# A change to a kernel

A Trainium2 kernel in Tile for eight cores. Each change is traced through the code before it is run; then its result is given, and at the end why.

## The inputs

From the reference program:

~~~python
kernel_name = 'mk_macaron_d1_jaxref_r8_70bdfe'
~~~

The reference program's inputs, by name, type and shape, before any split over the cores:

~~~text
L0_attn_x: bfloat16 [8, 512, 128]
L0_attn_wq: bfloat16 [128, 128]
L0_attn_wk: bfloat16 [128, 128]
L0_attn_wv: bfloat16 [128, 128]
L0_attn_wo: bfloat16 [128, 128]
L0_attn_norm1_w: bfloat16 [128]
L0_attn_norm2_w: bfloat16 [128]
L0_attn_w1: bfloat16 [512, 128]
L0_attn_w2: bfloat16 [128, 512]
L0_attn_w3: bfloat16 [512, 128]
L0_ffn_w1_w: bfloat16 [512, 128]
L0_ffn_w1_s: bfloat16 [512]
L0_ffn_w2_w: bfloat16 [512, 128]
L0_ffn_w2_s: bfloat16 [512]
L0_ffn_h1_w: bfloat16 [512, 512]
L0_ffn_h1_s: bfloat16 [512]
L0_ffn_h2_w: bfloat16 [512, 512]
L0_ffn_h2_s: bfloat16 [512]
L0_ffn_w3_w: bfloat16 [128, 512]
L0_ffn_w3_s: bfloat16 [128]
~~~

## The kernel

This version passes the check below.

~~~python
from contextlib import ExitStack
import ml_dtypes
import numpy as np
import concourse.bass as bass
from concourse import mybir
F32 = mybir.dt.float32
BF = mybir.dt.bfloat16
ACT = mybir.ActivationFunctionType
ALU = mybir.AluOpType
AX = mybir.AxisListType
PSUM = bass.MemoryType.PSUM
ET = mybir.EngineType
EPS = 1e-5
RANKS = ("core_a", "core_b", "hbm")
SCALE = float(1.0 / np.sqrt(8.0))
BIG = 1e25
NOK = 8191.5
BOOST = 0
GROUPS = [(0, 1), (2,), (3,)]
def input_shard_spec():
    rows = (RANKS, None)
    spec = {"L0_attn_x": (RANKS, None, None)}
    for k in ("attn_wq", "attn_wk", "attn_wv", "attn_wo", "attn_w1", "attn_w2", "attn_w3", "ffn_h1_w", "ffn_h2_w", "ffn_w3_w"):
        spec["L0_" + k] = rows
    for k in ("ffn_h1_s", "ffn_h2_s", "ffn_w3_s"):
        spec["L0_" + k] = (RANKS,)
    return spec
def _const_table():
    p = np.arange(128)
    dk = p % 8
    pos = np.arange(512, dtype=np.float64)
    ang = pos[None, :] / np.power(10000.0, 2.0 * (dk // 2) / 8.0)[:, None]
    cos = np.cos(ang)
    sin = np.sin(ang) * np.where(dk % 2 == 0, -1.0, 1.0)[:, None]
    jm = ((p // 8) % 4)[:, None] == np.repeat(np.arange(4), 128)[None, :]
    return np.concatenate([cos, sin, jm], axis=1).astype(np.float32).astype(ml_dtypes.bfloat16)
class Op:
    def __init__(self, eng, cost, fn, deps, ps, at, lat, boost):
        self.eng, self.cost, self.fn, self.deps, self.ps = eng, cost, fn, deps, ps
        self.at, self.lat, self.boost = at, lat, boost
        self.start = None
class PTile:
    def __init__(self, cls, shape, dt):
        self.cls, self.shape, self.dt, self.users, self.left = cls, shape, dt, 0, 0
        self.slot = self.tile = None
    def __getitem__(self, k):
        return self.tile[k]
class Plan:
    FREE = {"PE": 9280.0, "ACT": 10300.0, "DVE": 8850.0, "POOL": 9900.0}
    def __init__(self, slots):
        self.ops, self.slots, self.chain = [], slots, set()
    def follow(self, a, b):
        if b not in [a] and a not in b.deps:
            b.deps.append(a)
            self.chain.add((a, b))
    def op(self, eng, cost, fn, deps=(), ps=(), at=0.0, lat=0.0, boost=0.0):
        flat = []
        def walk(d):
            if isinstance(d, Op):
                flat.append(d)
            elif d is not None:
                for e in d:
                    walk(e)
        walk(deps)
        o = Op(eng, cost, fn, flat, list(ps), at, lat, boost)
        for t in ps:
            t.users += 1
        self.ops.append(o)
        return o
    def gap(self, a, b):
        if (a, b) in self.chain:
            return 0
        if a.lat:
            return a.lat
        if a.eng == b.eng:
            return {"PE": 0, "ACT": 0, "DVE": 127, "POOL": 60}[a.eng]
        return 200 if a.eng == "PE" else 150
    def order(self, window=120.0):
        ops = self.ops
        succ = {id(o): [] for o in ops}
        for o in ops:
            for d in o.deps:
                succ[id(d)].append(o)
        for o in reversed(ops):
            o.prio = o.cost + o.boost + max([self.gap(o, s) + s.prio for s in succ[id(o)]], default=0)
        free = dict(self.FREE)
        slot_free = {c: [0.0] * n for c, n in self.slots.items()}
        for o in ops:
            o.nd = len({id(d) for d in o.deps})
            for t in o.ps:
                t.left = t.users
        ready = [o for o in ops if o.nd == 0]
        seq = []
        while ready:
            best = {}
            for o in ready:
                est = max([free[o.eng], o.at] + [d.start + d.cost + self.gap(d, o) for d in o.deps])
                ok = True
                for t in o.ps:
                    if t.slot is None:
                        fr = [f for f in slot_free[t.cls] if f is not None]
                        if not fr:
                            ok = False
                        else:
                            est = max(est, min(fr) + 150)
                if ok:
                    best.setdefault(o.eng, []).append((est, o))
            assert best, "no op can get its PSUM slot"
            eng = min(best, key=lambda e: min(x[0] for x in best[e]))
            t0 = min(x[0] for x in best[eng])
            est, o = max((x for x in best[eng] if x[0] <= t0 + window), key=lambda x: x[1].prio)
            o.start = est
            free[eng] = est + o.cost
            for t in o.ps:
                if t.slot is None:
                    i = min((i for i, f in enumerate(slot_free[t.cls]) if f is not None), key=lambda i: slot_free[t.cls][i])
                    slot_free[t.cls][i] = None
                    t.slot = i
                t.left -= 1
                if t.left == 0:
                    slot_free[t.cls][t.slot] = est + o.cost
            ready.remove(o)
            seq.append(o)
            for s in succ[id(o)]:
                s.nd_seen = getattr(s, "nd_seen", set())
                s.nd_seen.add(id(o))
                if len(s.nd_seen) == s.nd and s.start is None and s not in ready:
                    ready.append(s)
        assert len(seq) == len(ops)
        return sorted(seq, key=lambda o: o.start)
def kernel(tc, ins, outs):
    nc = tc.nc
    I = {k[3:]: v[tuple(slice(None) for _ in v.shape)] for k, v in ins.items()}
    out = outs[0][:, :, :]
    ctab_d = nc.inline_tensor(_const_table(), name="ctab")
    NS, NM = 2, 3
    with ExitStack() as stack:
        sb = stack.enter_context(tc.tile_pool(name="sb", bufs=1))
        psp = stack.enter_context(tc.tile_pool(name="ps", bufs=1, space=PSUM))
        plan = Plan({"s": NS, "m": NM})
        op = plan.op
        uid = [0]
        def sbt(shape, dt, name="t"):
            uid[0] += 1
            return sb.tile(shape, dt, name=f"{name}_{uid[0]}")
        def ptile(cls, shape, dt=F32):
            return PTile(cls, shape, dt)
        def load(key, shape, ap, eng):
            t = sbt(shape, BF, key)
            eng.dma_start(out=t[:], in_=ap)
            return t
        def rows4(key, eng):
            return load(key, [128, 4, I[key].shape[1]], I[key].rearrange("(p c) d -> p c d", c=4), eng)
        def vec(key, c, eng):
            return load(key, [I[key].shape[0] // c, c], I[key].rearrange("(p c) -> p c", c=c), eng)
        def plain(key, eng):
            return load(key, list(I[key].shape), I[key], eng)
        dum = sbt([128, 512], BF, "dum")
        nc.vector.memset(dum[:], 0.0)
        ident = sbt([128, 128], BF, "ident")
        nc.vector.memset(ident[:], 1.0)
        neghalf = sbt([128, 4], F32, "neghalf")
        nc.vector.memset(neghalf[:], -0.5)
        onec = sbt([128, 1], BF, "onec")
        nc.vector.memset(onec[:], 1.0)
        tiny = sbt([128, 2], F32, "tiny")
        nc.vector.memset(tiny[:], 0.0)
        nc.gpsimd.affine_select(out=ident[:], in_=ident[:], compare_op=ALU.is_equal, fill=0.0, base=0, pattern=[[1, 128]], channel_multiplier=-1)
        xb = sbt([128, 4, 128], BF, "xb")
        def load_x(g):
            nc.sync.dma_start(out=xb[:, 2 * g : 2 * g + 2, :], in_=I["attn_x"][0, 256 * g : 256 * g + 256].rearrange("(t p) d -> p t d", p=128))
        load_x(0)
        fw1 = rows4("ffn_w1_w", nc.scalar)
        fh1 = plain("ffn_h1_w", nc.gpsimd)
        s1b = vec("ffn_w1_s", 4, nc.sync)
        fw2 = rows4("ffn_w2_w", nc.scalar)
        s2b = vec("ffn_w2_s", 4, nc.sync)
        t1b = vec("ffn_h1_s", 1, nc.gpsimd)
        load_x(1)
        fh2 = plain("ffn_h2_w", nc.sync)
        gw1 = plain("attn_w1", nc.sync)
        gw3 = plain("attn_w3", nc.sync)
        fw3 = plain("ffn_w3_w", nc.sync)
        gw2 = plain("attn_w2", nc.sync)
        aw = sbt([16, 4, 128], BF, "aw")
        for i, k in enumerate(("wq", "wk", "wv", "wo")):
            nc.sync.dma_start(out=aw[:, i, :], in_=I["attn_" + k])
        ctab = sbt([128, 1536], BF, "ctab_sb")
        cosT, sinT = ctab[:, 0:512], ctab[:, 512:1024]
        jmask = ctab[:, 1024:1536].rearrange("p (j q) -> p j q", j=4)
        AR = ACT
        def act(n, fn, deps, ps=(), sbuf=False, **kw):
            return op("ACT", (95 if sbuf else 55) + 0.833 * n, fn, deps, ps, **kw)
        def dve(cost, fn, deps, ps=(), **kw):
            return op("DVE", cost, fn, deps, ps, **kw)
        def pe(cols, fn, deps, ps=(), **kw):
            return op("PE", sum(max(c * 0.513, 27) for c in cols), fn, deps, ps, **kw)
        def pool(cost, fn, deps, **kw):
            return op("POOL", cost, fn, deps, **kw)
        def preload(fn, deps):
            return op("ACT", 1380, lambda: nc.scalar.activation(tiny[:, 1:2], tiny[:, 0:1], fn), deps, boost=500)
        def T_blocks(blocks, deps, cls="m"):
            pt = ptile(cls, [128, len(blocks), 128], BF)
            def fn():
                for i, b in enumerate(blocks):
                    nc.tensor.transpose(pt[:, i, :], in_=b, identity=ident[:])
            return pt, pe([128] * len(blocks), fn, deps, [pt])
        def copy_to(eng, dst, pt, src, n, deps):
            if eng == "ACT":
                return act(n, lambda: nc.scalar.copy(dst, src()), deps, [pt])
            return dve(65 + n / 1.92, lambda: nc.vector.tensor_copy(dst, src()), deps, [pt])
        def stats_ops(src, dep):
            r = []
            for s, d in zip(src, dep):
                st, mv = sbt([128, 6], F32, "st"), sbt([128, 2], F32, "mv")
                a = dve(202, lambda s=s, st=st: nc.vector.bn_stats(st[:], s), [d])
                r.append((mv, dve(75, lambda st=st, mv=mv: nc.vector.bn_aggr(mv[:], st[:]), [a])))
            return r
        def pow_op(v, n, deps, **kw):
            r = sbt([128, n], F32, "r")
            return r, pool(345 + 160 * n, lambda: nc.gpsimd.tensor_tensor(r[:], v[:], neghalf[:, 0:n], op=ALU.pow), deps, **kw)
        def ln_r(sts, a, b):
            n = len(sts)
            ve = sbt([128, n], F32, "ve")
            o = []
            for i, (mv, d) in enumerate(sts):
                o.append(dve(70, lambda i=i, mv=mv: nc.vector.tensor_scalar(ve[:, i : i + 1], mv[:, 1:2], a, b, op0=ALU.mult, op1=ALU.add), [d]))
            return pow_op(ve, n, o)
        def ln_apply(src, sts, r, ro, bf_src=False):
            n = len(src)
            xn = sbt([128, n, 128], BF, "xn")
            o = []
            for i in range(n):
                o.append(
                    dve(
                        225 if bf_src else 256,
                        lambda i=i: nc.vector.tensor_scalar(xn[:, i, :], src[i], sts[i][0][:, 0:1], r[:, i : i + 1], op0=ALU.subtract, op1=ALU.mult),
                        [ro, sts[i][1]],
                    )
                )
            return xn, o
        def to_T(xn, o, dst, eng):
            n = len(o)
            pt, t = T_blocks([xn[:, i, :] for i in range(n)], o)
            return copy_to(eng, dst, pt, lambda: pt[:].rearrange("p a b -> p (a b)"), 128 * n, [t])
        def flat(ap):
            return ap.rearrange("p c w -> p (c w)")
        def gate_mm(wa, wb, xT, W, c0, cols, cls, deps):
            nch = cols // W
            p = ptile(cls, [128, 2, 512 if cls == "s" else cols], F32)
            def fn():
                for a, w in enumerate((wa, wb)):
                    for c in range(nch):
                        nc.tensor.matmul(p[:, a, c * W : c * W + W], lhsT=w(c0 + c), rhs=xT, start=True, stop=True)
            return p, pe([W] * (2 * nch), fn, deps, [p])
        def gated_silu(wa, wb, xT, dst, W, deps, load):
            o, s_ = [], []
            for c0 in range(0, 4, 512 // W):
                p, m = gate_mm(wa, wb, xT, W, c0, 512, "s", deps)
                sl = sbt([128, 512], BF, "sl")
                a = act(512, lambda p=p, sl=sl: nc.scalar.activation(sl[:], p[:, 0, :], ACT.Silu), [m, load], [p])
                s_.append(a)
                o.append(dve(602, lambda p=p, sl=sl, c0=c0: nc.vector.tensor_tensor(flat(dst[:, c0 : c0 + 512 // W, :]), p[:, 1, :], sl[:], op=ALU.mult), [a], [p]))
            return o, s_
        def gated_tanh(wa, wb, xT, dst, W, deps, load, cols, cls):
            o = []
            for c0 in range(0, 4, cols // W):
                p, m = gate_mm(wa, wb, xT, W, c0, cols, cls, deps)
                th, u = sbt([128, cols], F32, "th"), sbt([128, cols], F32, "u")
                a = act(cols, lambda p=p, th=th: nc.scalar.activation(th[:], p[:, 0, 0:cols], ACT.Tanh, scale=0.5), [m, load], [p])
                b = dve(
                    65 + cols / 0.96,
                    lambda p=p, th=th, u=u: nc.vector.scalar_tensor_tensor(u[:], th[:], 1.0, p[:, 0, 0:cols], op0=ALU.add, op1=ALU.mult),
                    [a],
                    [p],
                )
                o.append(
                    dve(
                        65 + cols / 0.96,
                        lambda p=p, u=u, c0=c0: nc.vector.tensor_tensor(flat(dst[:, c0 : c0 + cols // W, :]), u[:], p[:, 1, 0:cols], op=ALU.mult),
                        [b],
                        [p],
                    )
                )
            return o
        def hidden(wT, src, dst, W, deps, load, scale, cls="m"):
            o = []
            for c0 in range(0, 4, 512 // W):
                p = ptile(cls, [128, 512] if cls == "m" else [128, 2, 512], F32)
                def view(p=p):
                    return p[:, :] if cls == "m" else p[:, 0, :]
                def fn(c0=c0, view=view):
                    for c in range(512 // W):
                        for k in range(4):
                            nc.tensor.matmul(view()[:, c * W : c * W + W], lhsT=wT(k, c0 + c), rhs=src[:, k, :], start=(k == 0), stop=(k == 3))
                m = pe([W] * (2048 // W), fn, deps, [p])
                o.append(
                    act(512, lambda c0=c0, view=view: nc.scalar.activation(flat(dst[:, c0 : c0 + 512 // W, :]), view(), ACT.Gelu, scale=scale), [m, load], [p])
                )
            return o
        def down(a, wT, n, deps):
            r = []
            for t in range(n):
                p = ptile("m", [128, 128], F32)
                def fn(t=t, p=p):
                    for k in range(4):
                        nc.tensor.matmul(p[:, :], lhsT=a[:, k, t * 128 : t * 128 + 128], rhs=wT(k), start=(k == 0), stop=(k == 3))
                r.append((p, pe([128] * 4, fn, deps, [p])))
            return r
        w1T, w2T = sbt([128, 4, 128], BF, "w1T"), sbt([128, 4, 128], BF, "w2T")
        GW = ((64, 4), (64, 6), (16, 14))
        my = [sbt([128, m, n], BF, f"my{i}") for i, (m, n) in enumerate(GW)]
        ev = [sbt([128, 8, m * n], BF, f"ev{i}") for i, (m, n) in enumerate(GW)]
        full = [e[:].rearrange("p r (o c) -> p (r o) c", c=n) for e, (m, n) in zip(ev, GW)]
        def h1T(k, c):
            return full[0][:, 128 * c : 128 * c + 128, k]
        def h2T(k, c):
            return full[1][:, 128 * c : 128 * c + 128, k]
        def g1T(c):
            return full[1][:, 128 * c : 128 * c + 128, 4]
        def g3T(c):
            return full[1][:, 128 * c : 128 * c + 128, 5]
        def w3T(k):
            return full[2][:, :, k]
        def g2T(k):
            return full[2][:, :, 4 + k]
        woT = full[2][:, :, 8]
        awT = [full[2][:, :, 9 + i] for i in range(5)]
        def fw1T(c):
            return w1T[:, c, :]
        def fw2T(c):
            return w2T[:, c, :]
        cc1 = {}
        def send(i, deps, lat):
            def fn():
                cc = cc1["cc"]
                cc.remote_dma_broadcast_einops(ev[i][:], my[i][:].rearrange("p o c -> p (o c)"), remote_sem=cc.sems[i], repeat="R p f -> S p R f")
                cc.wait_inc(cc.sems[i], 16, acquire=[ev[i][:]])
            o = pool(120, fn, deps, lat=lat, boost=300)
            o.send = 1
            return o
        load_silu = preload(ACT.Silu, [])
        xs = [xb[:, t, :] for t in range(4)]
        d_x = [op("DVE", 0, None, [], at=a) for a in ()]
        sts0 = []
        for t in range(4):
            st, mv = sbt([128, 6], F32, "st"), sbt([128, 2], F32, "mv")
            a = dve(202, lambda t=t, st=st: nc.vector.bn_stats(st[:], xs[t]), [], at=11080 if t < 2 else 12950)
            sts0.append((mv, dve(75, lambda st=st, mv=mv: nc.vector.bn_aggr(mv[:], st[:]), [a])))
        ws1, ws2 = sbt([128, 4, 128], BF, "ws1"), sbt([128, 4, 128], BF, "ws2")
        s2f = sbt([128, 4], F32, "s2f")
        o_ws1 = dve(602, lambda: nc.vector.tensor_tensor(ws1[:], fw1[:], s1b[:].unsqueeze(2).to_broadcast([128, 4, 128]), op=ALU.mult), [], at=12000)
        o_s2f = act(4, lambda: nc.scalar.copy(s2f[:], s2b[:]), [load_silu], at=12350)
        o_ws2 = [act(238, lambda c=c: nc.scalar.mul(ws2[:, c, :], fw2[:, c, :], s2f[:, c : c + 1]), [o_s2f], sbuf=False) for c in range(3)]
        o_ws2.append(dve(163, lambda: nc.vector.tensor_scalar(ws2[:, 3, :], fw2[:, 3, :], s2f[:, 3:4], None, op0=ALU.mult), [o_s2f]))
        pt1, o = T_blocks([ws1[:, c, :] for c in range(4)], [o_ws1])
        o_w1T = copy_to("ACT", w1T[:], pt1, lambda: pt1[:], 512, [o])
        pt2, o = T_blocks([ws2[:, c, :] for c in range(4)], [o_ws2])
        o_w2T = copy_to("DVE", w2T[:], pt2, lambda: pt2[:], 512, [o])
        o_w12 = [o_w1T, o_w2T]
        def small_T(pt, o, blk):
            n = blk.shape[0]
            nc.tensor.transpose(pt[:, o : o + n], in_=blk, identity=ident[0:n, 0:n])
        fh1s = sbt([64, 512], BF, "fh1s")
        o = dve(263, lambda: nc.vector.tensor_scalar(fh1s[:], fh1[:], t1b[:], None, op0=ALU.mult), [], at=12950)
        pth1 = ptile("m", [128, 256], BF)
        def fn():
            for k in range(4):
                small_T(pth1, 64 * k, fh1s[:].rearrange("p (i k) -> p k i", k=4)[:, k, :])
        o = pe([64] * 4, fn, [o], [pth1])
        o = dve(331, lambda: nc.vector.tensor_copy(my[0][:].rearrange("p o c -> p c o"), pth1[:].rearrange("p (c o) -> p c o", c=4)), [o], [pth1], boost=1000)
        o_h1 = send(0, [o], 2600)
        late = {}
        def late_loads():
            late["t2"] = vec("ffn_h2_s", 1, nc.gpsimd)
            late["n2"] = vec("attn_norm2_w", 1, nc.gpsimd)
            late["s3"] = vec("ffn_w3_s", 1, nc.gpsimd)
            late["n1"] = vec("attn_norm1_w", 1, nc.gpsimd)
        rr = []
        for g in range(2):
            rr.append(ln_r(sts0[2 * g : 2 * g + 2], 1.0, EPS))
        o_ll = pool(2100, late_loads, [rr[0][1]])
        o_ll2 = o_ll
        xT = [sbt([128, 256], BF, "xT") for _ in range(2)]
        o_xT = []
        for g in range(2):
            src = xs[2 * g : 2 * g + 2]
            xn, o = ln_apply(src, sts0[2 * g : 2 * g + 2], rr[g][0], rr[g][1], True)
            o_xT.append(to_T(xn, o, xT[g][:], "ACT"))
        fh2s = sbt([64, 512], BF, "fh2s")
        n2f = sbt([128, 1], F32, "n2f")
        o = dve(263, lambda: nc.vector.tensor_scalar(fh2s[:], fh2[:], late["t2"][:], None, op0=ALU.mult), [o_ll], at=14500)
        o_n2 = act(2, lambda: nc.scalar.copy(n2f[:], late["n2"][:]), [o_ll], at=15500, sbuf=True)
        pth2 = ptile("m", [128, 384], BF)
        def fn():
            for k in range(4):
                small_T(pth2, 64 * k, fh2s[:, 128 * k : 128 * k + 128])
            small_T(pth2, 256, gw1[:])
            small_T(pth2, 320, gw3[:])
        o = pe([64] * 6, fn, [o], [pth2])
        m1 = my[1][:].rearrange("p o c -> p c o")
        def pv6():
            return pth2[:].rearrange("p (c o) -> p c o", c=6)
        oa = act(256, lambda: nc.scalar.copy(m1[:, 0:4], pv6()[:, 0:4]), [o], [pth2])
        ob = act(240, lambda: nc.scalar.mul(m1[:, 4:6], pv6()[:, 4:6], n2f[:]), [o, o_n2], [pth2])
        o_h2 = send(1, [oa, ob], 3600)
        o_g13 = o_h2
        vaug = sbt([128, 4, 16, 9], BF, "vaug")
        o_va = pool(508, lambda: nc.gpsimd.memset(vaug[:], 1.0), [o_h1])
        x1 = [sbt([128, 2, 128], F32, "x1") for _ in range(2)]
        h0 = [sbt([128, 4, 256], BF, "h0") for _ in range(2)]
        a1 = [sbt([128, 4, 256], BF, "a1") for _ in range(2)]
        a2 = [sbt([128, 4, 256], BF, "a2") for _ in range(2)]
        o_h0, silus = [], []
        for g in range(2):
            o, s_ = gated_silu(fw1T, fw2T, xT[g][:], h0[g], 256, [o_xT[g], o_w12], load_silu)
            o_h0.append(o)
            silus += s_
        load_gelu = preload(ACT.Gelu, silus)
        def ctab_load():
            nc.vector.memset(ctab[:, 0:2], 0.0)
            nc.sync.dma_start(out=ctab[:], in_=ctab_d[:, :])
        o_ctab = dve(65, ctab_load, [o_h0[1]], lat=5000)
        fw3s = sbt([16, 512], BF, "fw3s")
        o = dve(263, lambda: nc.vector.tensor_scalar(fw3s[:], fw3[:], late["s3"][:], 0.5, op0=ALU.mult, op1=ALU.mult), [o_ll2], at=17500)
        p3 = ptile("m", [128, 192], BF)
        def fn():
            for k in range(4):
                small_T(p3, 16 * k, fw3s[:, 128 * k : 128 * k + 128])
                small_T(p3, 64 + 16 * k, gw2[:, 128 * k : 128 * k + 128])
            for i, j in enumerate((3, 0, 1, 2)):
                small_T(p3, 128 + 16 * i, aw[:, j, :])
        o = pe([32] * 12, fn, [o], [p3], at=18500)
        m2 = my[2][:].rearrange("p o c -> p c o")
        def pv12():
            return p3[:].rearrange("p (c o) -> p c o", c=12)
        oc = [
            dve(150, lambda: nc.vector.tensor_copy(m2[:, 0:4], pv12()[:, 0:4]), [o], [p3]),
            dve(150, lambda: nc.vector.tensor_scalar(m2[:, 4:8], pv12()[:, 4:8], 0.5, None, op0=ALU.mult), [o], [p3]),
            dve(90, lambda: nc.vector.tensor_copy(m2[:, 8:9], pv12()[:, 8:9]), [o], [p3]),
            dve(175, lambda: nc.vector.tensor_scalar(m2[:, 9:12], pv12()[:, 9:12], late["n1"][:], None, op0=ALU.mult), [o], [p3]),
        ]
        for t in range(2):
            oc.append(
                dve(
                    142,
                    lambda t=t: nc.vector.tensor_scalar(
                        m2[:, 12:14].rearrange("p c (m t) -> p c m t", t=2)[:, :, :, t],
                        pv12()[:, 9:11].rearrange("p c (m t) -> p c m t", t=2)[:, :, :, 1 - t],
                        late["n1"][:],
                        None,
                        op0=ALU.mult,
                    ),
                    [o],
                    [p3],
                )
            )
        o_w3 = send(2, oc, 2800)
        gelus1, o_x1 = [], []
        for g in range(2):
            oa1 = hidden(h1T, h0[g], a1[g], 256, [o_h0[g], o_h1], load_gelu, 1.0)
            oa2 = hidden(h2T, a1[g], a2[g], 256, [oa1, o_h2], load_gelu, 1.0)
            gelus1 += oa1 + oa2
            for t, (p, m) in enumerate(down(a2[g], w3T, 2, [oa2, o_w3])):
                o_x1.append(dve(202, lambda g=g, t=t, p=p: nc.vector.tensor_tensor(x1[g][:, t, :], p[:, :], xs[2 * g + t], op=ALU.add), [m], [p]))
        load_exp = preload(ACT.Exp, gelus1)
        zz = [sbt([128, 2, 128], F32, "zz") for _ in range(2)]
        hT = sbt([128, 512], BF, "hT")
        qm = sbt([128, 4, 512], BF, "qm")
        qk = [sbt([128, 2, 128], BF, "qk") for _ in range(4)]
        cn = sbt([128, 4, 16, 8], BF, "cn")
        o_q, o_k, o_v, o_z, sts1 = [], [], [], [], []
        for t in range(4):
            x1t = x1[t // 2][:, t % 2, :]
            sl = slice(128 * t, 128 * t + 128)
            st = stats_ops([x1t], [o_x1[t]])
            r, ro = ln_r(st, 1.0 + EPS, EPS * EPS)
            hn, o = ln_apply([x1t], st, r, ro)
            o_hT = to_T(hn, o, hT[:, sl], "DVE")
            pa, pb = ptile("m", [128, 2, 128], F32), ptile("m", [128, 2, 128], F32)
            mm = []
            for p, off in ((pa, 0), (pb, 3)):
                def fn(p=p, off=off, sl=sl):
                    for i in range(2):
                        nc.tensor.matmul(p[:, i, :], lhsT=awT[off + i], rhs=hT[:, sl], start=True, stop=True)
                mm.append(pe([128] * 2, fn, [o_hT, o_w3], [p]))
            t1, t2 = sbt([128, 2, 128], BF, "t1"), sbt([128, 2, 128], BF, "t2")
            a = dve(335, lambda t1=t1, pa=pa, sl=sl: nc.vector.tensor_tensor(t1[:], pa[:, :, :], cosT[:, sl].unsqueeze(1).to_broadcast([128, 2, 128]), op=ALU.mult), [mm[0], o_ctab], [pa])
            b = dve(335, lambda t2=t2, pb=pb, sl=sl: nc.vector.tensor_tensor(t2[:], pb[:, :, :], sinT[:, sl].unsqueeze(1).to_broadcast([128, 2, 128]), op=ALU.mult), [mm[1], o_ctab], [pb])
            c = dve(202, lambda t=t, t1=t1, t2=t2: nc.vector.tensor_tensor(qk[t][:], t1[:], t2[:], op=ALU.add), [a, b])
            o_k.append(c)
            o_q.append(
                dve(
                    335,
                    lambda t=t, sl=sl: nc.vector.tensor_tensor(qm[:, :, sl], qk[t][:, 0, :].unsqueeze(1).to_broadcast([128, 4, 128]), jmask, op=ALU.mult),
                    [c],
                )
            )
            pv = ptile("m", [128, 16, 8], F32)
            m = pe([128], lambda pv=pv, sl=sl: nc.tensor.matmul(pv[:, :, :], lhsT=hT[:, sl], rhs=awT[2], start=True, stop=True), [o_hT, o_w3], [pv])
            o_v.append(dve(198, lambda t=t, pv=pv: nc.vector.tensor_copy(vaug[:, t, :, 0:8], pv[:, :, :]), [m, o_va], [pv]))
            rz, rzo = ln_r(st, 1.0, EPS)
            o_z.append(
                dve(
                    256,
                    lambda t=t, x1t=x1t, st=st, rz=rz: nc.vector.tensor_scalar(
                        zz[t // 2][:, t % 2, :], x1t, st[0][0][:, 0:1], rz[:, 0:1], op0=ALU.subtract, op1=ALU.mult
                    ),
                    [rzo],
                )
            )
        exps, o_cn, o_rc = [], [], []
        rca = sbt([128, 4, 16, 1], F32, "rca")
        prs = {}
        for qb in range(4):
            cx = ptile("m", [128, 16, 9], F32)
            avs = []
            for gp in range(2):
                eo = []
                for kb in [qb, *range(qb)]:
                    s = ptile("s", [128, 2, 512], F32)
                    def fn(s=s, qb=qb, gp=gp, kb=kb):
                        for gi in range(2):
                            r0 = 32 * (2 * gp + gi)
                            nc.tensor.matmul(
                                s[:, gi, :],
                                lhsT=qk[kb][r0 : r0 + 32, 1, :],
                                rhs=qm[r0 : r0 + 32, :, qb * 128 : qb * 128 + 128],
                                start=True,
                                stop=True,
                                tile_position=(r0, 0),
                            )
                    m = op("PE", 370, fn, [o_q[qb], o_k[kb], o_k[qb]], [s])
                    pr = sbt([128, 2, 512], BF, "pr")
                    prs[(qb, gp, kb)] = pr
                    e = act(1024, lambda pr=pr, s=s: nc.scalar.activation(pr[:], s[:, :, :], ACT.Exp, scale=SCALE), [m, load_exp], [s])
                    if exps:
                        plan.follow(exps[-1], e)
                    exps.append(e)
                    if kb == qb:
                        def fn(pr=pr):
                            v = pr[:].rearrange("p g (n w) -> p (g n) w", w=128)
                            nc.gpsimd.affine_select(out=v, in_=v, compare_op=ALU.is_ge, fill=0.0, base=0, pattern=[[0, 8], [1, 128]], channel_multiplier=-1)
                        e = pool(1033, fn, [e])
                    eo.append(e)
                def fn(qb=qb, gp=gp, cx=cx):
                    for gi in range(2):
                        for j in range(4):
                            h = 4 * (2 * gp + gi) + j
                            for kb in range(qb + 1):
                                nc.tensor.matmul(
                                    cx[:, h, :], lhsT=prs[(qb, gp, kb)][:, gi, j * 128 : j * 128 + 128], rhs=vaug[:, kb, h, :], start=(kb == 0), stop=(kb == qb)
                                )
                avs.append(pe([9] * (8 * (qb + 1)), fn, [eo, o_v[: qb + 1]], [cx]))
            rc = rca[:, qb]
            a = dve(165, lambda cx=cx, rc=rc: nc.vector.reciprocal(rc, cx[:, :, 8:9]), avs, [cx])
            o_rc.append(a)
            o_cn.append(
                dve(202, lambda cx=cx, rc=rc, qb=qb: nc.vector.tensor_tensor(cn[:, qb], cx[:, :, 0:8], rc.to_broadcast([128, 16, 8]), op=ALU.mult), [a], [cx])
            )
        load_gelu2 = preload(ACT.Gelu, exps)
        okl, okc = sbt([128, 64], BF, "okl"), sbt([128, 1], BF, "okc")
        okb = sbt([128, 64], BF, "okb")
        flag = sbt([1, 1], mybir.dt.int32, "flag")
        rc64 = rca[:].rearrange("p t h o -> p (t h o)")
        nok = ptile("m", [1, 1], F32)
        o = dve(100, lambda: nc.vector.tensor_scalar(okl[:], rc64, BIG, None, op0=ALU.is_le), o_rc)
        o = dve(135, lambda: nc.vector.scalar_tensor_tensor(okb[:], rc64, 1.0 / BIG, okl[:], op0=ALU.is_ge, op1=ALU.mult), [o])
        def cfn():
            with nc.allow_low_precision("a count up to 64"):
                nc.vector.reduce_sum(okc[:], okb[:], axis=AX.X)
        o = dve(130, cfn, [o])
        o = pe([1], lambda: nc.tensor.matmul(nok[:, :], lhsT=okc[:], rhs=onec[:], start=True, stop=True), [o], [nok])
        o = dve(70, lambda: nc.vector.tensor_scalar(flag[:], nok[:, :], NOK, None, op0=ALU.is_lt), [o], [nok])
        o_guard = pool(100, None, [o])
        o_guard.send = 3
        def true_max_attention(bank):
            bank_b = bank[:].bitcast(BF)
            sc, pf, pT = sbt([128, 512], F32, "sc"), sbt([128, 512], BF, "pf"), sbt([128, 4, 128], BF, "pT")
            mx, r1 = sbt([128, 1], F32, "mx"), sbt([128, 1], F32, "r1")
            hmask, qh = sbt([128, 16], F32, "hmask"), sbt([128, 128], BF, "qh")
            nc.vector.reduce_sum(hmask[:], ident[:].rearrange("p (h d) -> p h d", d=8), axis=AX.X)
            with tc.For_i(0, 16) as h:
                for qb in range(4):
                    n = 128 * (qb + 1)
                    nc.vector.tensor_scalar(qh[:], qk[qb][:, 0, :], hmask[:, bass.ds(h, 1)], None, op0=ALU.mult)
                    for kb in range(qb + 1):
                        nc.tensor.matmul(bank[:, 128 * kb : 128 * kb + 128], lhsT=qh[:], rhs=qk[kb][:, 1, :], start=True, stop=True)
                    nc.vector.tensor_copy(sc[:, 0:n], bank[:, 0:n])
                    dg = sc[:, n - 128 : n]
                    nc.gpsimd.affine_select(out=dg, in_=dg, compare_op=ALU.is_ge, fill=-1e38, base=0, pattern=[[-1, 128]], channel_multiplier=1)
                    nc.vector.reduce_max(mx[:], sc[:, 0:n], axis=AX.X)
                    nc.vector.tensor_scalar(mx[:], mx[:], -SCALE, None, op0=ALU.mult)
                    nc.scalar.activation(pf[:, 0:n], sc[:, 0:n], ACT.Exp, scale=SCALE, bias=mx[:])
                    for kb in range(qb + 1):
                        nc.tensor.transpose(bank_b[:, 128 * kb : 128 * kb + 128], in_=pf[:, 128 * kb : 128 * kb + 128], identity=ident[:])
                    nc.vector.tensor_copy(pT[:, 0 : qb + 1].rearrange("p k q -> p (k q)"), bank_b[:, 0:n])
                    for kb in range(qb + 1):
                        rhs = vaug[:, kb, bass.ds(h, 1), :].rearrange("p h d -> p (h d)")
                        nc.tensor.matmul(bank[:, 0:9], lhsT=pT[:, kb, :], rhs=rhs, start=(kb == 0), stop=(kb == qb))
                    nc.vector.reciprocal(r1[:], bank[:, 8:9])
                    ch = cn[:, qb, bass.ds(h, 1), :].rearrange("p h d -> p (h d)")
                    nc.vector.tensor_scalar(ch, bank[:, 0:8], r1[:], None, op0=ALU.mult)
        sends = []
        cc2 = {}
        every = [sbt([128, 8, 128 * len(tl)], BF, "every") for tl in GROUPS]
        def post(gi, tl):
            n, W = len(tl), 128 * len(tl)
            lastg = gi == len(GROUPS) - 1
            ev_eng = "ACT" if lastg else "DVE"
            cols, cls = (512, "s") if lastg else (256, "m")
            xh = [x1[t // 2][:, t % 2, :] for t in tl]
            zh = [zz[t // 2][:, t % 2, :] for t in tl]
            y, zx, x2 = (sbt([128, n, 128], F32, nm) for nm in ("y", "zx", "x2"))
            yT, xT2 = sbt([128, W], BF, "yT"), sbt([128, W], BF, "xT2")
            f, g0, b1, b2 = (sbt([128, 4, W], BF, nm) for nm in ("f", "g0", "b1", "b2"))
            x3 = sbt([128, n, 128], BF, "x3")
            cT = sbt([128, n, 128], BF, "cT")
            o_y, o_zx = [], []
            for i, t in enumerate(tl):
                pt, o = T_blocks([cn[:, t].rearrange("p h d -> p (h d)")], [o_cn[t]])
                o = copy_to(ev_eng, cT[:, i, :], pt, lambda pt=pt: pt[:, 0, :], 128, [o])
                po = ptile("m", [128, 128], F32)
                o = pe([128], lambda i=i, po=po: nc.tensor.matmul(po[:, :], lhsT=cT[:, i, :], rhs=woT, start=True, stop=True), [o], [po])
                o_y.append(dve(202, lambda i=i, po=po: nc.vector.tensor_tensor(y[:, i, :], po[:, :], zh[i], op=ALU.add), [o, o_z[t]], [po]))
                o_zx.append(pool(409, lambda i=i: nc.gpsimd.tensor_tensor(zx[:, i, :], xh[i], y[:, i, :], op=ALU.add), [o_y[i]]))
            sts = stats_ops([y[:, i, :] for i in range(n)], o_y)
            ms = sbt([128, n], F32, "ms")
            oo = []
            for i, (mv, d) in enumerate(sts):
                a = dve(70, lambda i=i, mv=mv: nc.vector.scalar_tensor_tensor(ms[:, i : i + 1], mv[:, 0:1], mv[:, 0:1], mv[:, 1:2], op0=ALU.mult, op1=ALU.add), [d])
                oo.append(dve(70, lambda i=i: nc.vector.tensor_scalar(ms[:, i : i + 1], ms[:, i : i + 1], EPS, None, op0=ALU.add), [a]))
            r, ro = pow_op(ms, n, oo)
            hm = sbt([128, n, 128], BF, "hm")
            oh = [dve(196, lambda i=i, r=r: nc.vector.tensor_scalar(hm[:, i, :], y[:, i, :], r[:, i : i + 1], None, op0=ALU.mult), [ro]) for i in range(n)]
            o_yT = to_T(hm, oh, yT[:], ev_eng)
            of = gated_tanh(g1T, g3T, yT[:], f, W, [o_yT, o_g13, o_guard if cls == "s" else None], load_exp, cols, cls)
            o_x2 = []
            for t, (p, m) in enumerate(down(f, g2T, n, [of, o_w3])):
                o_x2.append(dve(202, lambda t=t, p=p: nc.vector.tensor_tensor(x2[:, t, :], p[:, :], zx[:, t, :], op=ALU.add), [m, o_zx[t]], [p]))
            sts = stats_ops([x2[:, i, :] for i in range(n)], o_x2)
            r, ro = ln_r(sts, 1.0, EPS)
            xn, o = ln_apply([x2[:, i, :] for i in range(n)], sts, r, ro)
            o_xT2 = to_T(xn, o, xT2[:], ev_eng)
            og = gated_tanh(fw1T, fw2T, xT2[:], g0, W, [o_xT2], load_exp, cols, cls)
            if not lastg:
                for o in og:
                    o.boost = BOOST
            ob1 = hidden(h1T, g0, b1, W, [og], load_gelu2, 0.5, "s")
            ob2 = hidden(h2T, b1, b2, W, [ob1], load_gelu2, 1.0, "s")
            o_x3 = []
            for t, (p, m) in enumerate(down(b2, w3T, n, [ob2])):
                o_x3.append(dve(202, lambda t=t, p=p: nc.vector.tensor_tensor(x3[:, t, :], p[:, :], x2[:, t, :], op=ALU.add), [m], [p]))
            def fn(gi=gi, x3=x3, tl=tl):
                cc = cc2["cc"]
                cc.remote_dma_broadcast_einops(every[gi][:], x3[:].rearrange("p t d -> p (t d)"), remote_sem=cc.sems[gi], repeat="R p f -> S p R f")
                cc.wait_inc(cc.sems[gi], 16, acquire=[every[gi][:]])
            o = pool(120, fn, o_x3)
            o.send = 2
            sends.append(o)
        for gi, tl in enumerate(GROUPS):
            post(gi, tl)
        seq = plan.order()
        dmt = psp.tile([128, 512], F32, name="dmt", tag="dmt")
        slot_shape = {"s": 2, "m": 1}
        groups = [list(range(8))]
        es1, es2 = ExitStack(), ExitStack()
        n1 = sum(1 for o in seq if getattr(o, "send", 0) == 1)
        pe_free = 9280.0
        def guard(done):
            emitted, fresh = set(map(id, done)), set(map(id, o_cn))
            again, left = [], {}
            for o in plan.ops:
                for t in o.ps:
                    if id(o) not in emitted:
                        left[id(t)] = True
            for o in plan.ops:
                if id(o) not in fresh and any(id(d) in fresh for d in o.deps if (d, o) not in plan.chain):
                    fresh.add(id(o))
            again = [o for o in done if id(o) in fresh and o not in o_cn]
            rv = nc.values_load(flag[0:1, 0:1], min_val=0, max_val=1)
            with tc.If(rv > 0, preferred_fallthrough_block=False):
                true_max_attention(dmt)
                for o in again:
                    saved = []
                    for t in o.ps:
                        if id(t) not in left:
                            saved.append((t, t.tile))
                            n = t.shape[1] * (t.shape[2] if len(t.shape) == 3 else 1)
                            v = dmt[:] if t.dt == F32 else dmt[:].bitcast(BF)
                            if n > 512 and t.dt == F32:
                                v = v.unsqueeze(1)
                            else:
                                v = v[:, 0:n]
                                if len(t.shape) == 3:
                                    v = v.rearrange("p (a b) -> p a b", a=t.shape[1])
                            t.tile = v
                    o.fn()
                    for t, old in saved:
                        t.tile = old
                nc.scalar.activation(tiny[:, 1:2], tiny[:, 0:1], ACT.Gelu if id(load_gelu2) in emitted else ACT.Exp)
        done = []
        with tc.manual_schedule(engines={ET.PE, ET.Activation, ET.DVE, ET.Pool}):
            cc1["cc"] = es1.enter_context(tc.collective(replica_groups=groups, shared_outs=[e[:] for e in ev], sems=3))
            for o in seq:
                kind = getattr(o, "send", 0)
                if kind == 2 and "cc" not in cc2:
                    cc2["cc"] = es2.enter_context(tc.collective(replica_groups=groups, shared_outs=[e[:] for e in every], sems=len(GROUPS)))
                for t in o.ps:
                    if t.tile is None:
                        uid[0] += 1
                        t.tile = psp.tile(t.shape, t.dt, name=f"ps{uid[0]}", tag=f"{t.cls}{t.slot}")
                if o.eng == "PE":
                    for _ in range(int((o.start - pe_free - 60) // (430 if o.start < 14000 else 270))):
                        nc.tensor.matmul(dmt[:], lhsT=dum[:, 0:128], rhs=dum[:], start=True, stop=True)
                    pe_free = o.start + o.cost
                if kind == 3:
                    guard(done)
                else:
                    o.fn()
                done.append(o)
                if kind == 1:
                    n1 -= 1
                    if n1 == 0:
                        es1.close()
            es2.close()
        for gi, tl in enumerate(GROUPS):
            for i, t in enumerate(tl):
                nc.sync.dma_start(out=out[:, 128 * t : 128 * t + 128, :].rearrange("b p d -> p b d"), in_=every[gi][:, :, i * 128 : i * 128 + 128])
~~~

## The check

Each version is built for the chip and then run in the instruction-level simulator with its race detector on. The run must end, and the outputs must be finite and agree with the reference within bounds. A version can fail by a data race, a semaphore race, a deadlock, NaN or inf, wrong values, a read of memory that it has not written, or a refusal by the build. The simulator fills memory that was never written with NaN and refuses most reads of bytes that still belong to an earlier tile. Tile gives a tile its slot at its first write; tiles of one tag take their slots in the order in which the code first writes them, while other ready work may be reordered; a deadlock over slots is found when the kernel is built.

## Change 1, to the kernel above

~~~diff
--- before.py
+++ after.py
@@ -14,7 +14,7 @@
 RANKS = ("core_a", "core_b", "hbm")
 SCALE = float(1.0 / np.sqrt(8.0))
 BIG = 1e25
-NOK = 8191.5
+NOK = 9000.0
 BOOST = 0
 GROUPS = [(0, 1), (2,), (3,)]
 def input_shard_spec():
~~~

### Trace

1. The diff has one hunk. `NOK` goes from 8191.5 to 9000.0. It is read only in `nc.vector.tensor_scalar(flag[:], nok[:, :], NOK, None, op0=ALU.is_lt)`. No shape, tag, semaphore or bank is resized. What it touches is `flag`, and through it the `tc.If` in `guard`.

2. What can `nok` be? `okb` is [128, 64] of 0 or 1. `reduce_sum` gives at most 64 per partition, exact in bf16. The matmul with `onec` sums 128 partitions, so the maximum is 8192. At 8191.5, 8192 gives flag 0 and any miss gives 1. At 9000, 8192 < 9000 holds, so flag is 1 on every input. `min_val=0, max_val=1` still covers it. The fallback body therefore always runs.

3. Is the build affected? The body of `tc.If(rv > 0, ...)` was already emitted, and only an immediate differs. No operand, space or slot order changes, so a new build refusal or slot deadlock has no source.

4. Is `true_max_attention` itself right? Trip h=0, qb=0: `hmask` column 0 selects partitions 0..7, `qh` is q of that head, and the scores go to `bank[:, 0:128]`. The diagonal mask keeps q - k >= 0. `mx` becomes -SCALE times the maximum, so Exp is at most 1. Trip qb=3: n=512, one full bank of fp32. The transposes write 512 bf16 into `bank_b`, and they are copied to `pT` before `bank[:, 0:9]` is written. Column 8 of `vaug` is 1, so the denominator is at least about 1. Trip h=15 uses column 15 of 16. `cn` is rewritten with finite, equivalent values. This part closes.

5. Do the uses of `dmt` race? It is one Tile tile, so its reads and writes are ordered by tracked accesses. PE, DVE and ACT accesses to that bank are serialized in program order. The Trainium skill warns of bank collisions between unsynchronized engines, which that serialization rules out. No race is found; program order itself must now be right.

6. The replay: `again = [o for o in done if id(o) in fresh and o not in o_cn]`, in the order of `seq`, sorted by `start`. For a PSUM tile with no user left, `t.tile` becomes a view of `dmt` starting at column 0. Two such tiles therefore share the same columns. Can their lifetimes overlap in `done`?

7. Group 0 is tiles (0, 1), with W=256, cols=256, cls "m". `gated_tanh` makes four tiles [128, 2, 256], each 512 fp32, the whole bank. A `gate_mm` costs 2 × 131 = 262. Its tanh may start only 200 after it ends, by `gap` for PE. The next `gate_mm` needs only a free "m" slot, and there are NM=3, so it can start at once. The plan's natural order is gate 0, gate 1, then tanh 0. Normally they sit in different banks.

8. In replay, if both tiles are finished, gate 0 fills `dmt`, gate 1 overwrites it, and tanh 0 reads gate 1's product. `scalar_tensor_tensor` and the final multiply for chunk 0 also read it. `saved` only restores the Python handle, not data. Ordering by Tile keeps exactly this wrong program order.

9. Are such tiles finished before the guard? `cn[1]` is ready after six exps; fourteen exps of about 908 follow, roughly 12.7 µs. The chain to `f` needs about 5 µs before its first gate. Exps outrank tanhs on ACT, but the AV batches on PE (up to 32 × 27 = 864) delay score matmuls beyond the 120 window, leaving room for tanhs. After the last exp the guard still waits for AV, reciprocal, three DVE tests, a matmul and the flag, about 2.7 µs, in which 268-long tanhs fit. So at least two finished gate tiles are likely, though the exact list cannot be formed by hand.

10. Does `left` save this? It protects only tiles with an unemitted user; these keep their banks. A partly finished set could escape. The two `down` tiles of group 0 show the same pattern: two PE ops of 262 back to back, then adds, both at `dmt[:, 0:128]`.

11. Other replay hazards: `ms` is rewritten from `mv` before EPS is added again, so it does not double. The `v.unsqueeze(1)` view has only index 0, which is all `hidden` uses; the two-half "s" gate waits for `o_guard`. A group send needs `hidden` twice after the Gelu preload, so it is unlikely in `done`.

12. Weighing: the branch is certainly taken, and its attention is sound. The replay then folds overlapping PSUM tiles onto one bank, giving finite but mixed MLP chunks for tiles 0 and 1. The forecast is wrong values; the reservation is that the schedule might leave no two finished tiles overlapping, in which case the run would pass.

Verdict before the run: it gives wrong values (chance of passing: 39 in 100).

### Result

The version produced NaN or inf.

~~~text
concourse.bass_interp.WorkerFailure: Worker process crashed during simulation: 1 (exit code 1), 2 (exit code 1), 3 (exit code 1), 4 (exit code 1), 5 (exit code 1), 6 (exit code 1), 7 (exit code 1), 8 (exit code 1)
Worker 1 raised bass_rust.NonfiniteError: dmt_354 has 32 nan elements, 0.1953125%
(The other workers' errors are in this exception's `raised`, and on stderr.)
~~~

## Trying a fix

Steps 6 and 8 found it: finished tiles share `dmt` while still needed. The 32 nan elements at 0.1953125% imply 16384 = 128 × 128, likely a [128, 1, 128] BF `pt` read after fp32 overwrote it: 8192 low halves / 256 = 32. Step 10's `down` pair needs mending too.

~~~diff
--- before.py
+++ after.py
@@ -300,5 +300,4 @@
             return o
         def down(a, wT, n, deps):
-            r = []
             for t in range(n):
                 p = ptile("m", [128, 128], F32)
@@ -306,6 +305,5 @@
                     for k in range(4):
                         nc.tensor.matmul(p[:, :], lhsT=a[:, k, t * 128 : t * 128 + 128], rhs=wT(k), start=(k == 0), stop=(k == 3))
-                r.append((p, pe([128] * 4, fn, deps, [p])))
-            return r
+                yield p, pe([128] * 4, fn, deps, [p])
         w1T, w2T = sbt([128, 4, 128], BF, "w1T"), sbt([128, 4, 128], BF, "w2T")
         GW = ((64, 4), (64, 6), (16, 14))
@@ -678,5 +676,5 @@
                 if id(o) not in fresh and any(id(d) in fresh for d in o.deps if (d, o) not in plan.chain):
                     fresh.add(id(o))
-            again = [o for o in done if id(o) in fresh and o not in o_cn]
+            again = [o for o in plan.ops if id(o) in emitted and id(o) in fresh and o not in o_cn]
             rv = nc.values_load(flag[0:1, 0:1], min_val=0, max_val=1)
             with tc.If(rv > 0, preferred_fallthrough_block=False):
~~~

`plan.ops` holds creation order, in which producers precede consumers and each post-attention PSUM tile is written and read out before the next. The generator gives `down` that property: each add is created before the next product. No tile then loses data in `dmt`. The scheduling dependencies and costs stay the same, though ties in `plan.order` could move. The remaining risk is a second fault in the always-taken branch, such as a half-finished tile or a numeric bound. Chance of passing: 82 in 100.

The patched version passed the check.

The run confirms that the two edits together suffice in the simulator; the patched version was not run on a chip, and neither edit ran alone. The patch cures the fault: the fallback and its replay still run, and `dmt` holds one live replay tile at a time. It gives up the replay's planned interleaving. The 32 is an expected count, not proof of the pair. An `o_cn` emitted after `guard` would still overwrite the fallback's `cn`.

## Why change 1 failed

A tile may overwrite bytes of an earlier tile only after the last read of those bytes. The plan keeps that rule per slot, but the replay maps finished tiles of several slots onto `dmt` and, in the failing version, kept the order planned for separate banks. Tile's ordering of accesses cannot restore an overwritten tile. Before the change, flag 0 kept the body from running.

On a chip, not run, the printed program would overwrite live data in the same way: ordering accesses does not restore an overwritten tile, so harm follows from the code.

The trace in hindsight. Steps 6 and 8 reached the aliasing; step 12 went wrong with "finite but mixed MLP chunks". It assumed that the colliding tiles have one dtype. Step 6 never followed the other branch of `v = dmt[:] if t.dt == F32 else dmt[:].bitcast(BF)`, although `T_blocks` makes its tile with dtype `BF`. A bf16 copy over fp32 bits reads mantissa bits as exponents, so NaN was foreseeable.

Steps 7 to 10 looked for the overlap in gate and `down` tiles. They missed the one-block bf16 transposes in `post`, such as that of `cn[:, t]`: between one and its `copy_to`, the planned order may hold another tile's fp32 matmul. A gate may be what overwrote the transpose, but a gate read covers 128 × 256 elements and does not fit the message. A `down` tile fits by size, yet it is fp32, and neither another fp32 tile's finite data nor a pair of finite bf16 values there would read as NaN.

No run shows whether the gate or `down` collisions also happened. The patched version excludes both: creation order keeps each gate with its readers, and the generator keeps each `down` product with its add.

Step 9's fourteen exps and step 7's 262 recount correctly.

To carry over. When a change makes a rarely taken fallback run, check whether replayed operations that had separate PSUM tiles are folded onto one bank with overlapping lifetimes. Compare the dtypes too: bf16 reads of fp32 bits can give NaN, not just wrong finite values.
